# A change to a kernel

A Trainium2 kernel in raw Bass. Each change is traced through the code before it is run; then its result is given, and at the end why.

## The inputs

The reference program's inputs, by name, type and shape:

~~~text
x: float32 [64, 32, 512]
cond_128: float32 [64, 128]
fside_S_0: float32 [32]
L0_cond_W0: float32 [128, 128]
L0_cond_b0: float32 [128]
L0_cond_W1: float32 [128, 128]
L0_cond_b1: float32 [128]
L0_cond_W2: float32 [128, 8]
L0_cond_b2: float32 [8]
L0_cond_weight: float32 [8, 32, 32, 1]
L0_cond_bias_k: float32 [8, 32]
L0_ffn_W_gate: float16 [1792, 512]
L0_ffn_W_up: float16 [1792, 512]
L0_ffn_W_down: float16 [512, 1792]
L1_cond_weight: float32 [32, 8, 9]
L1_cond_c_weight: float32 [32, 128]
L1_ffn_W_base: float32 [512, 512]
L1_ffn_b_base: float32 [512]
L1_ffn_W_router: float32 [8, 512]
L1_ffn_A_stack: float32 [8, 16, 512]
L1_ffn_B_stack: float32 [8, 512, 16]
L2_cond_W0: float32 [128, 128]
L2_cond_b0: float32 [128]
L2_cond_W1: float32 [128, 128]
L2_cond_b1: float32 [128]
L2_cond_W2: float32 [128, 8]
L2_cond_b2: float32 [8]
L2_cond_weight: float32 [8, 32, 32, 1]
L2_cond_bias_k: float32 [8, 32]
L2_ffn_router_weight: float32 [64, 512]
L2_ffn_router_bias: float32 [64]
L2_ffn_expert_bias: float32 [64, 512]
L3_cond_W0: float32 [128, 128]
L3_cond_b0: float32 [128]
L3_cond_W1: float32 [128, 128]
L3_cond_b1: float32 [128]
L3_cond_W2: float32 [128, 8]
L3_cond_b2: float32 [8]
L3_cond_weight: float32 [8, 32, 32, 1]
L3_cond_bias_k: float32 [8, 32]
L3_ffn_weight: float32 [512, 512]
L3_ffn_bias: float32 [512]
L3_ffn_gate_w: float32 [8, 512]
L3_ffn_in_channel_scale: float32 [8, 512]
L3_ffn_out_channel_scale: float32 [8, 512]
~~~

## The kernel

This version passes the check below. Parts that the changes do not touch are left out, as marked.

~~~python
from contextlib import ExitStack
import concourse.bass as bass
from concourse import mybir
F32 = mybir.dt.float32
F32R = mybir.dt.float32r
ALU = mybir.AluOpType
ACT = mybir.ActivationFunctionType
AX = mybir.AxisListType.X
P = 128
D = 512
S = D // P
ROWS = 32
NB = 64
TB = P // ROWS
NT = NB // TB
GT = 4
G = NT // GT
GB = GT * TB
TOK = GT * P
K = 8
HID = 128
FF = 1792
M = FF // P
E1, RANK, TOP1 = 8, 16, 2
LORA_SCALE = 32.0 / RANK
AR = E1 * RANK + E1
E2 = 64
LOWEST = -3.0e38
E3 = 8
NPAD = 96
QUAD = 32
TAPS, PAD = 9, 4
CB = 3
DT, CG = 4, 8
Q = ROWS // CG
WIN = 64
ds = bass.ds
def build(nc, A, out):
    ctx = ExitStack()
    with ctx:
        def sb(name, shape, dt=F32):
            return ctx.enter_context(nc.sbuf_tensor(name, shape, dt))
        def sem(name):
            return ctx.enter_context(nc.semaphore(name))
        def views(t, *widths):
            at, out = 0, []
            for w in widths:
                out.append(t[:, at:at + w])
                at += w
            return out
# ... lines 51 to 53 left out
        with ExitStack() as first:
            cS = [first.enter_context(nc.sbuf_tensor(f"cS{n}", [P, GT, D], F32)) for n in range(2)]
        c_hi = sb("c_hi", [P, S, TOK], F32R)
        c_lo = sb("c_lo", [P, S, TOK], F32R)
        with ExitStack() as first:
            def sb0(name, dt):
                return first.enter_context(nc.sbuf_tensor(name, [P, 2, TOK], dt))
            silu, hff, h_hi, h_lo = sb0("silu", F32), sb0("hff", F32), sb0("h_hi", F32R), sb0("h_lo", F32R)
        with ExitStack() as first:
            cS += [first.enter_context(nc.sbuf_tensor(f"cS{n}", [P, GT, D], F32)) for n in (2, 3)]
        c_hi_odd = sb("c_hi_odd", [P, S, TOK], F32R)
        c_lo_odd = sb("c_lo_odd", [P, S, TOK], F32R)
        agg = sb("agg", [P, 3, NT, ROWS])
# ... lines 67 to 71 left out
        with ExitStack() as early:
            pack_d = early.enter_context(nc.sbuf_tensor("pack_d", [P, 3 * HID + 3 * K], F32))
            h1 = early.enter_context(nc.sbuf_tensor("h1", [P, 3, NB], F32))
            h2 = early.enter_context(nc.sbuf_tensor("h2", [P, 3, NB], F32))
            att_m = early.enter_context(nc.sbuf_tensor("att_m", [NB, 3, NT * K], F32))
            strip2 = early.enter_context(nc.sbuf_tensor("strip2", [NB, TB, ROWS], F32))
            place2 = early.enter_context(nc.sbuf_tensor("place2", [NB, G, TB], F32))
            strip_sum = early.enter_context(nc.sbuf_tensor("strip_sum", [NB, 2, GT], F32))
            group_sum = early.enter_context(nc.sbuf_tensor("group_sum", [NB, 3, G], F32))
# ... lines 81 to 85 left out
        wk, kbias, bmask, ident, cwT = views(pack_c, 3 * K * ROWS, 3 * ROWS, TB, P, ROWS)
# ... lines 87 to 95 left out
        ones = sb("ones", [P, P])
# ... lines 97 to 99 left out
        with ExitStack() as first:
            wl0 = first.enter_context(nc.sbuf_tensor("wl0", [P, M, 2 * S * P + D], F32R))
# ... lines 102 to 106 left out
        with ExitStack() as first:
            def sb1(name, shape):
                return first.enter_context(nc.sbuf_tensor(name, shape, F32))
# ... lines 110 to 120 left out
        lgT2 = sb("lgT2", [P, 2 * P])
        lgT = lgT2[:, 0:P]
        wr2 = sb("wr2", [P, S, NPAD])
        wr3 = sb("wr3", [P, S, NPAD])
        small2 = sb("small2", [P, E2])
        rbT, tsum = small2[:, 0:1], small2[:, GT:2 * GT]
        eb2 = sb("eb2", [P, D])
# ... lines 128 to 134 left out
        y_dram = nc.dram_tensor("y_dram", (2, NB, ROWS * S, WIN), F32).ap()
        w_dram = nc.dram_tensor("w_dram", (ROWS, S, CB * P), F32).ap()
        x_dram = nc.dram_tensor("x_dram", (NB * ROWS, D), F32).ap()
        bias_dram = nc.dram_tensor("bias_dram", (NB, 4, ROWS), F32).ap()
        ps = ctx.enter_context(nc.psum_tensor("ps", [P, 8, 512], F32))
        def bank(i):
            return ps[:, i, :]
        def halves(g):
            return (c_hi_odd, c_lo_odd) if g % 2 else (c_hi, c_lo)
# ... lines 144 to 146 left out
        def bias_of(l, g):
            return bias_odd if l == 3 and g % 2 else bias_bc[:]
        def bias_ready(l, g):
            if l < 3:
                return s_bias_bc[l], 16 * (g + 1)
            return (s_bias3_odd if g % 2 else s_bias3_even), 16 * (g // 2 + 1)
        early_x = stg[:].rearrange("p q b n -> p (q b n)")
        def xT(g):
            if g < 2:
                return early_x[:, g * GT * D:(g + 1) * GT * D].rearrange("p (b n) -> p b n", b=TB)
            return xs[:] if g == 2 else osc[:]
        def blk_of(l, g):
            return blk_odd if l == 3 and g % 2 else blk
        exps3, shares3 = [bank(4)[:, n * P:n * P + GT * E3].rearrange("p (j e) -> p j e", e=E3) for n in (2, 3)]
        def cT3(g):
            return xs if g % 2 else cT
# ... lines 163 to 200 left out
        s_cond_mm = [sem(f"s_cond_mm{i}") for i in range(4)]
        s_cT = [sem(f"s_cT{i}") for i in range(4)]
        s_product = [sem(f"s_product{i}") for i in range(4)]
        s_x_new = [sem(f"s_x_new{i}") for i in range(4)]
# ... lines 205 to 222 left out
        s_router2 = sem("s_router2")
        s_shifted2 = sem("s_shifted2")
        s_exp2 = sem("s_exp2")
# ... lines 226 to 235 left out
        s_cS = sem("s_cS")
        s_c_turned = sem("s_c_turned")
        s_lgT2 = sem("s_lgT2")
# ... lines 239 to 255 left out
        s_scaled_lo_even = sem("s_scaled_lo_even")
        s_scaled_lo_odd = sem("s_scaled_lo_odd")
        s_bias3 = [sem(f"s_bias3_{g}") for g in range(G)]
        s_rescaled = sem("s_rescaled")
        s_tail = sem("s_tail")
        s_out = sem("s_out")
        block = ctx.enter_context(nc.Block())
        COND = {0: 0, 2: 1, 3: 2}
        UPPER = [4, 5, 6, 7]
        ORDER3 = (3, 0, 1, 2)
        MIXED2 = 4 * (G - 1) + 4 * G
        LOADS23 = 16 * 8
        def order2(g):
            return tuple((max(g - 1, 0) + n) % GT for n in range(GT))
        def base2(g):
            return GT if g == 0 else 0
        def experts_bank(g, j):
            return bank((5, 6, 7, g)[j])
        def cT2(g):
            return cS[G - 1] if g == 0 else cT
        HALVES = (slice(0, D // 2), slice(D // 2, D))
        STG = 16 * Q * DT
        WLOADS = 16 * 2 * CB * Q
        LOADS1 = 16 * 10
        @block.sync
        def _(sp):
            xd = A["x"].rearrange("(j p) n -> p j n", p=P)
            od = out.rearrange("(j p) n -> p j n", p=P)
            sp.dma_start(pack_a[:], A["pack_a"]).then_inc(s_pack_a, 16)
            sp.dma_start(pack_d[:], A["pack_d"]).then_inc(s_pack_d, 16)
            sp.dma_start(pack_c[:], A["pack_c"]).then_inc(s_pack_c, 16)
            sp.dma_start(xs[:], xd[:, 0:GT, :]).then_inc(s_staged[0], 16)
            def bias(l, g):
                if l == 3 and g == 0:
                    sp.wait_ge(s_cT[1], G * S)
                elif l == 3 and g == 1:
                    for r in range(2):
                        sp.wait_ge(s_y[r], 16 * 2 * G)
                elif l == 3:
                    sp.wait_ge(s_cT[3], (g - 1) * S)
                elif l > 0 or g > 0:
                    before, done = (l, g * S) if g else (l - 1, G * S)
                    sp.wait_ge(s_cT[before], done)
                src = bias_dram[g * GB:(g + 1) * GB, l, :].unsqueeze(0).broadcast_to([P, GB, ROWS])
                dst = bias_of(l, g).rearrange("p (b o) -> p b o", o=ROWS)
                sp.dma_start(dst, src).then_inc(bias_ready(l, g)[0], 16)
            def regroup(g):
                for r in range(2):
                    sp.wait_ge(s_y[r], 16 * 2 * (g + 1))
                if g:
                    sp.wait_ge(s_cond_mm[1], g * Q)
                for dt in range(DT):
                    at = 2 - (dt + 1) // 2
                    for q in range(Q):
                        src = y_dram[(dt + 1) % 2, g * GB:(g + 1) * GB, q * P // Q:(q + 1) * P // Q, :]
                        sp.dma_start(stg[dt * ROWS:(dt + 1) * ROWS, q, :, at:at + WIN],
                                     src.rearrange("b p c -> p b c")).then_inc(s_staged[1], 16)
            def put_back(g):
                for j in range(g * GT, (g + 1) * GT):
                    sp.wait_ge(s_parted, j + 1)
                    dst = y_dram[:, j * TB:(j + 1) * TB].rearrange("h b (c s) n -> (b c) h (s n)", s=S)
                    sp.dma_start(dst, halves_x[:, j % 2].rearrange("p h s c -> p h (s c)")).then_inc(s_y[j % 2], 16)
            def spill(g):
                sp.wait_ge(s_x_new[1], GT * (g + 1))
                dst = x_dram[g * TOK:(g + 1) * TOK].rearrange("(j p) n -> p j n", p=P)
                sp.dma_start(dst, x_all[:, g * GT:(g + 1) * GT, :]).then_inc(s_x_dram[g], 16)
            def fetch(g):
                sp.wait_ge(s_x_dram[g], 16)
                if g == 0:
                    sp.wait_ge(s_cond_mm[1], G * Q)
                if g == 2:
                    sp.wait_ge(s_cond_mm[0], G * S)
                for j in range(GT):
                    src = x_dram[(g * GT + j) * P:(g * GT + j + 1) * P].rearrange("(b i) n -> i b n", b=TB)
                    sp.dma_start(xT(g)[j * ROWS:(j + 1) * ROWS], src).then_inc(s_xT[g], 16)
            sp.wait_ge(s_btab, 2)
            sp.dma_start(bias_dram, btab[:]).then_inc(s_bias_dram, 16)
# ... lines 333 to 344 left out
            for g in range(1, G):
                bias(0, g)
                sp.wait_ge(s_cond_mm[0], g * S)
                sp.dma_start(xs[:], xd[:, g * GT:(g + 1) * GT, :]).then_inc(s_staged[0], 16)
                put_back(g - 1)
# ... lines 350 to 354 left out
            for n in range(4):
                at, h, to = n * ROWS, n // 2, n % 2
                rows = slice(h * WIN + to, (h + 1) * WIN, 2)
                for dst, src in ((war, "war"), (wbase, "wbase")):
                    sp.dma_start(dst[at:at + ROWS], A[src][rows]).then_inc(s_weights1, 16)
            for dst, src in ((bbase, "bbase"), (wlb, "wlb")):
                sp.dma_start(dst[:], A[src]).then_inc(s_weights1, 16)
# ... lines 362 to 370 left out
            for h in range(2):
                sp.dma_start(rbT[h * E2:(h + 1) * E2], A["rb2"][0:1, :].rearrange("o e -> e o")).then_inc(s_weights23, 16)
            regroup(3)
            bias(1, 3)
# ... lines 375 to 397 left out
            def weights(m0, m1):
                for m in range(m0, m1):
                    pool.dma_start(wl0[:, m, :], A["wl0"][m]).then_inc(s_slice[m], 16)
            chain = [0]
            def step(ins):
                chain[0] += 1
                ins.then_inc(s_pool_step, 1)
                pool.wait_ge(s_pool_step, chain[0])
            def mix(i, q):
                a = att_bc[:, i, q * GT * K:(q + 1) * GT * K].rearrange("p (j k) -> p j k", k=K)
                step(pool.tensor_tensor(prod[:], a.unsqueeze(3).broadcast_to([P, GT, K, ROWS]),
                                        wk[:, i].unsqueeze(1).broadcast_to([P, GT, K, ROWS]), ALU.mult))
                for n in (4, 2):
                    step(pool.tensor_tensor(prod[:, :, 0:n], prod[:, :, 0:n], prod[:, :, n:2 * n], ALU.add))
                step(pool.tensor_tensor(agg[:, i, q * GT:(q + 1) * GT], prod[:, :, 0], prod[:, :, 1], ALU.add))
            def split_c(g):
                for s in (0, 2):
                    pool.wait_ge(s_c_hi, S * g + s + 1)
                    pool.tensor_tensor(c_lo[:, s], cT[:, s], c_hi[:, s].bitcast(F32), ALU.subtract).then_inc(s_c_lo_even, 1)
# ... lines 417 to 430 left out
            def mask(o, a, b, op):
                built[0] += 1
                pool.tensor_tensor(o, a, b, op).then_inc(s_masks2, 1)
                pool.wait_ge(s_masks2, built[0])
# ... lines 435 to 463 left out
            def part(g):
                pool.wait_ge(s_x_new[0], GT * (g + 1))
                for j in range(g * GT, (g + 1) * GT):
                    if j >= 2:
                        pool.wait_ge(s_y[j % 2], 16 * (j // 2))
                    pool.tensor_copy(halves_x[:, j % 2],
                                     x_all[:, j, :].rearrange("p (s c h) -> p h s c", s=S, h=2)).then_inc(s_parted, 1)
# ... lines 471 to 474 left out
            def base_bias(g):
                for j in range(g * GT, (g + 1) * GT):
                    pool.tensor_tensor(x_all[:, j, :], x_all[:, j, :], bbase[:], ALU.add).then_inc(s_base_bias, 1)
# ... lines 478 to 497 left out
            def add_scaled(g):
                pool.wait_ge(s_x_new[2], GT * (g + 1))
                pool.wait_ge(s_cS_scaled, GT * (g + 1))
                pool.dma_start(x_all[:, g * GT:(g + 1) * GT, :], cS[g][:], accum_op=ALU.add).then_inc(s_cS_added[g], 16)
            for g in range(G):
                add_scaled(g)
            def split_x(g):
                hi, lo = halves(g)
                if g == 1:
                    pool.wait_ge(s_cS_added[3], 16)
                for s in (0, 2):
                    pool.wait_ge(s_scaled_hi, S * g + s + 1)
                    pool.tensor_tensor(lo[:, s], cT3(g)[:, s], hi[:, s].bitcast(F32), ALU.subtract).then_inc(s_scaled_lo_even, 1)
            def bias_3(g):
                pool.wait_ge(s_cond_mm[3], S * (g + 1))
                pool.dma_start(x_all[:, g * GT:(g + 1) * GT, :], A["bias3"].unsqueeze(1).broadcast_to([P, GT, D]),
                               accum_op=ALU.add).then_inc(s_bias3[g], 16)
            def finish_3(g, js):
                pool.wait_ge(s_bias3[g], 16)
                for j in js:
                    pool.wait_ge(s_rescaled, g * GT + j + 1)
                    xg = x_all[:, g * GT + j, :]
                    pool.tensor_tensor(xg, xg, t1[:, j], ALU.add).then_inc(s_x_new[3], 1)
# ... lines 521 to 536 left out
        def _(pe):
            def mm(o, l, r, start=True, stop=True):
                return pe.matmul(o, l, r, start=start, stop=stop)
            def cols(j):
                return slice(j * P, (j + 1) * P)
# ... lines 542 to 566 left out
            def nothing():
                pass
            def cond_chunk(l, g, s, b):
                for j in range(GT):
                    x = x_all[:, g * GT + j, cols(s)] if l == 3 else xs[:, j, cols(s)]
                    ins = mm(bank(b)[:, cols(j)], x, blk_of(l, g)[:, j])
                ins.then_inc(s_cond_mm[l], 1)
            def cond(l, g, banks, before):
                if l == 3:
                    pe.wait_ge(s_cS_added[g], 16)
                else:
                    pe.wait_ge(s_staged[l], 16 * (g + 1))
                pe.wait_ge(s_blk[l], g + 1)
                for s, b in enumerate(banks):
                    before[s]()
                    cond_chunk(l, g, s, b)
            def gate_up(g, m):
# ... lines 584 to 588 left out
                for u, done in ((0, s_gate), (1, s_up)):
# ... lines 590 to 593 left out
                    for c, s in passes:
                        if arriving and c is c_hi:
                            pe.wait_ge(s_c_hi, S * g + s + 1)
                        if arriving and c is c_lo:
                            pe.wait_ge(s_c_lo_odd if s % 2 else s_c_lo_even, 2 * g + s // 2 + 1)
                        first, last = s == 0 and c is c_hi, s == S - 1 and c is c_lo
                        ins = mm(bank(b + u), wl0[:, m, cols(u * S + s)], c[:, s], first, last)
                    ins.then_inc(done, 1)
            def down(g, m):
                pe.wait_ge(s_h_lo, g * M + m + 1)
                w = wl0[:, m, 2 * S * P:2 * S * P + D]
                for j in range(GT):
                    mm(bank(j), h_hi[:, m % 2, cols(j)], w, start=m == 0, stop=False)
                    ins = mm(bank(j), h_lo[:, m % 2, cols(j)], w, start=False, stop=m == M - 1)
                    if m == M - 1:
                        ins.then_inc(s_product[0], 1)
            def conv(g, q):
                if q == 0:
                    pe.wait_ge(s_staged[1], STG * (g + 1))
                for h in range(2):
                    ins = mm(bank(4 + q)[h * WIN:(h + 1) * WIN].rearrange("p (b a) -> p b a", a=ROWS),
                             wconv[:, q].rearrange("p t r o -> p (t r o)"),
                             stg[:, q, :, 1 + h * ROWS:1 + (h + 1) * ROWS])
                ins.then_inc(s_cond_mm[1], 1)
            def layer0(g, more):
                for m in range(M):
# ... lines 620 to 635 left out
            for ready, js in ((s_blk_half, (0, 1)), (s_blk[0], (2, 3))):
                pe.wait_ge(ready, 1)
                for s in range(S):
                    for j in js:
                        ins = mm(bank(4 + s)[:, cols(j)], xs[:, j, cols(s)], blk[:, j])
                    if 3 in js:
                        ins.then_inc(s_cond_mm[0], 1)
            pe.wait_ge(s_attT, 2)
            for l, i in COND.items():
# ... lines 645 to 653 left out
            def lora_a_router(g):
                pe.wait_ge(s_weights1, LOADS1)
                pe.wait_ge(s_cT[1], GT * g + GT)
                for j in range(GT):
                    for s in range(S):
                        ins = mm(bank(4 + j)[:, 0:AR], cT[:, s, cols(j)], war[:, s], s == 0, s == S - 1)
                ins.then_inc(s_lora_a, 1)
            def base(g, js, chunks=range(S)):
                for j in js:
                    for s in chunks:
                        mm(bank(j), cT[:, s, cols(j)], wbase[:, s], s == 0, False)
            def turn_hm(g, b):
                for j in range(GT):
                    ins = pe.transpose(bank(b)[:, cols(j)], hm[:, j], ident)
                ins.then_inc(s_hm_turned, 1)
            def lora_b(g):
                pe.wait_ge(s_hmT, g + 1)
                for j in range(GT):
                    mm(bank(j), hmT[:, cols(j)], wlb[:], False, True).then_inc(s_product[1], 1)
            def layer1(g):
                base(g, range(GT))
                pe.wait_ge(s_hm, g + 1)
                for q in range(Q - 1):
                    conv(g + 1, q)
                pe.wait_ge(s_turned1, Q * (g + 1) + 1)
                turn_hm(g, 4)
                conv(g + 1, Q - 1)
                lora_b(g)
                lora_a_router(g + 1)
                pe.wait_ge(s_x_new[1], GT * (g + 1))
            def mix_rows(g, places):
                for n in places:
                    j = order2(g)[n]
                    at = slice(j * ROWS, (j + 1) * ROWS)
                    if g == 1:
                        pe.wait_ge(s_x_new[1], GT * (G - 1) + j + 1)
                    if g >= 2 and n == GT - 1:
                        pe.wait_ge(s_x_new[2], GT * (g - 1))
                    for b in range(TB):
                        ins = mm(bank(base2(g) + j)[b * ROWS:(b + 1) * ROWS], agg[at, 1, g * GT + b], xT(g)[at, b])
                    ins.then_inc(s_cond_mm[2], 1)
            def turn_c(g, places=range(GT)):
                for n in places:
                    j = order2(g)[n]
                    pe.wait_ge(s_cS, GT * g + n + 1)
                    for s in range(S):
                        ins = pe.transpose(bank(base2(g) + j)[:, cols(s)], cS[g][:, j, cols(s)], ident)
                    ins.then_inc(s_c_turned, 1)
            def router2(g):
                pe.wait_ge(s_cT[2], GT * (g + 1))
                for s in range(S):
                    c = cT2(g)[:, s].rearrange("p (a h n) -> p h a n", a=2, h=2)
                    for h in range(2):
                        ins = mm(bank(4)[h * E2:(h + 1) * E2, 0:2 * P], wr2[:, s, 0:E2], c[:, h], s == 0, s == S - 1)
                ins.then_inc(s_router2, 1)
            def turn_logits2(g):
                pe.wait_ge(s_lgT2, g + 1)
                for a in range(2):
                    ins = pe.transpose(bank(4)[:, (2 + a) * P:(3 + a) * P], lgT2[:, cols(a)], ident)
                ins.then_inc(s_logits2, 1)
            def turn_weights(g):
                pe.wait_ge(s_wcat, g + 1)
                for a in range(2):
                    ins = pe.transpose(bank(4)[:, cols(a)], wcat[:, 2 * a:2 * a + 2].rearrange("p j e -> p (j e)"), ident)
                ins.then_inc(s_wcat_turned, 1)
            def experts2(g, a):
                pe.wait_ge(s_wT2, g + 1)
                for h in range(2):
                    e = slice(h * E2, (h + 1) * E2)
                    mm(experts_bank(g, 2 * a + h), wT2[e, cols(a)], eb2[e]).then_inc(s_product[2], 1)
            def last1(g):
                base(g, (0, 1))
                pe.wait_ge(s_hm, g + 1)
                turn_hm(g, 3)
                pe.wait_ge(s_xT[0], 16 * GT)
                pe.wait_ge(s_pool_step, MIXED2)
                mix_rows(0, range(GT))
                base(g, (2,))
                turn_c(0)
                pe.wait_ge(s_hmT, g + 1)
                base(g, (3,), (0, 1))
                pe.wait_ge(s_weights23, LOADS23)
                router2(0)
                base(g, (3,), (2,))
                turn_logits2(0)
                base(g, (3,), (3,))
                lora_b(g)
                turn_weights(0)
                pe.wait_ge(s_xT[1], 16 * GT)
                mix_rows(1, (0, 1))
                experts2(0, 0)
                mix_rows(1, (2, 3))
                turn_c(1)
            def layer2(g):
                if g:
                    turn_c(g + 1, (0, 1))
                    pe.wait_ge(s_x_new[2], GT * g)
                    mm(bank(7), ones[:], eb2[:])
                    turn_c(g + 1, (2, 3))
                    turn_weights(g)
                    experts2(g, 0)
                pe.wait_ge(s_cT[2], GT * (g + 1) + 1)
                experts2(g, 1)
                router2(g + 1)
                if g + 2 < G:
                    pe.wait_ge(s_xT[g + 2], 16 * GT)
                    mix_rows(g + 2, (0, 1, 2))
                turn_logits2(g + 1)
                if g + 2 < G:
                    mix_rows(g + 2, (3,))
            def last2(g):
                pe.wait_ge(s_cS_added[0], 16)
                pe.wait_ge(s_blk[3], 1)
                for s in ORDER3:
                    if s == ORDER3[-1]:
                        pe.wait_ge(s_x_new[2], GT * g)
                    cond_chunk(3, 0, s, s)
                turn_weights(g)
                experts2(g, 0)
                pe.wait_ge(s_cT[3], 1)
                experts2(g, 1)
                router3(0)
            def router3(g):
                pe.wait_ge(s_cT[3], S * (g + 1))
                for s in range(S):
                    for j in range(GT):
                        ins = mm(bank(4)[j * QUAD:(j + 1) * QUAD, 0:P], wr3[:, s, 0:QUAD], cT3(g)[:, s, cols(j)],
                                 s == 0, s == S - 1)
                ins.then_inc(s_router3, 1)
            def turn_logits3(g):
                pe.wait_ge(s_lgT3, g + 1)
                pe.transpose(bank(4)[:, P:2 * P], lgT, ident).then_inc(s_logits3, 1)
            def sign_product(g, j, chunks=range(S)):
                hi, lo = halves(g)
# ... lines 788 to 792 left out
                for part, s in passes:
                    if j == 0 and part is hi:
                        pe.wait_ge(s_scaled_hi, S * g + s + 1)
                    if j == 0 and part is lo:
                        pe.wait_ge(s_scaled_lo_odd if s % 2 else s_scaled_lo_even, 2 * g + s // 2 + 1)
                    first, last = s == 0 and part is hi, s == S - 1 and part is lo
                    ins = mm(bank(j), part[:, s, cols(j)], sgn[:, s], first, last)
                if last:
                    ins.then_inc(s_product[3], 1)
            def turn_routing(g):
                pe.wait_ge(s_rcat, g + 1)
                for j in range(GT):
                    ins = pe.transpose(bank(5)[:, cols(j)], rcat[:, j], ident)
                ins.then_inc(s_rcat_turned, 1)
            def in_scales(g):
                pe.wait_ge(s_wT3, g + 1)
                for s in range(S):
                    mm(bank(4 + s), in_w[:, cols(s)], wT[:]).then_inc(s_in_scale, 1)
            def out_scales(g, js=range(GT)):
                for j in js:
                    if g == 0:
                        pe.wait_ge(s_cT[3], S + j + 1)
                    if g:
                        pe.wait_ge(s_rescaled, GT * (g - 1) + j + 1)
                    mm(bank(j), wT[:, cols(j)], out_w[:]).then_inc(s_out_scale, 1)
            def cond3(g, second):
                free = [(lambda s=s: pe.wait_ge(s_scaled, S * (g - 1) + s + 1)) for s in range(S)]
                cond(3, g, UPPER, [free[0], lambda: (second(), free[1]()), free[2], free[3]])
            lora_a_router(0)
            pe.wait_ge(s_x_new[0], G * GT)
            with pe.Fori(0, G - 1) as g:
                layer1(g)
# ... lines 825 to 830 left out
            for s in range(S):
                if s == S - 1:
                    pe.wait_ge(s_x_new[2], NT)
                cond_chunk(3, 1, s, s)
                if s == 0:
# ... lines 836 to 874 left out
        def _(act):
            def copy(o, i):
                return act.activation(o, i, ACT.Copy)
# ... lines 878 to 881 left out
            for n, dst in enumerate((h1, h2)):
                for i in range(3):
                    at = 3 * n + i
                    act.wait_ge(s_mlp, at + 1)
                    act.activation(dst[:, i], bank(at)[:, 0:NB], ACT.Gelu, bias=net_b[:, at:at + 1]).then_inc(s_gelu, 1)
            act.wait_ge(s_att, 3)
            act.activation(att[:], att[:], ACT.Exp).then_inc(s_aexp, 1)
# ... lines 889 to 898 left out
            def split_c(g):
                for s in range(S):
                    act.wait_ge(s_cT[0], S * g + s + 1)
                    copy(c_hi[:, s], cT[:, s]).then_inc(s_c_hi, 1)
            def layer0(g, more):
                for m in range(M):
                    n = g * M + m
                    act.wait_ge(s_gate, n + 1)
                    act.activation(silu[:, m % 2], bank(4 + 2 * (m % 2)), ACT.Silu).then_inc(s_silu, 1)
                    act.wait_ge(s_h, n + 1)
                    copy(h_hi[:, m % 2], hff[:, m % 2]).then_inc(s_h_hi, 1)
                if more:
                    split_c(g + 1)
# ... lines 912 to 917 left out
            layer0(G - 1, False)
            def exp(s_ready, s_done, g, width):
                act.wait_ge(s_ready, g + 1)
                act.activation(ex[:, :, 0:width], lg[:, :, 0:width], ACT.Exp).then_inc(s_done, 1)
            for g in range(G):
                exp(s_shifted1, s_exp1, g, E1)
                act.wait_ge(s_hm_turned, g + 1)
                copy(hmT[:], bank(4 if g < G - 1 else 3)).then_inc(s_hmT, 1)
                if g == 2:
                    act.wait_ge(s_weights23, LOADS23)
                    act.wait_ge(s_product[0], G * GT)
                    for dst, src in ((in_w, inc3), (out_w, outc3)):
                        copy(dst[:], src[:]).then_inc(s_w_hi, 1)
                    act.activation(sgn[:], wsg[:], ACT.Sign).then_inc(s_w_hi, 1)
            def rows_out(g, places):
                for n in places:
                    j = order2(g)[n]
                    act.wait_ge(s_cond_mm[2], GT * g + n + 1)
                    act.activation(cS[g][:, j], bank(base2(g) + j), ACT.Identity,
                                   bias=biasN[:, g * GT + j:g * GT + j + 1]).then_inc(s_cS, 1)
            def layer2(g):
                act.wait_ge(s_router2, g + 1)
                act.activation(lgT2[:], bank(4)[:, 0:2 * P], ACT.Identity, bias=rbT).then_inc(s_lgT2, 1)
                if 0 < g < G - 1:
                    rows_out(g + 1, (0, 1))
                exp(s_shifted2, s_exp2, g, E2)
                if 0 < g < G - 1:
                    rows_out(g + 1, (2, 3))
                act.wait_ge(s_wcat_turned, g + 1)
                copy(wT2[:], bank(4)[:, 0:2 * P]).then_inc(s_wT2, 1)
                if g == 0:
                    rows_out(1, range(GT))
                act.wait_ge(s_share, g + 1)
                act.wait_ge(s_c_turned, GT * (g + 1))
                for j in range(GT):
                    act.activation(cS[g][:, j], cS[g][:, j], ACT.Copy, scale=stat[:, 3, j:j + 1]).then_inc(s_cS_scaled, 1)
            act.wait_ge(s_biasN, 1)
            rows_out(0, range(GT))
            for g in range(G):
                layer2(g)
            for g in range(G):
                act.wait_ge(s_router3, g + 1)
                copy(lgT, bank(4)[:, 0:P]).then_inc(s_lgT3, 1)
                act.wait_ge(s_shifted3, g + 1)
                act.activation(exps3, lg[:, :, 0:E3], ACT.Exp).then_inc(s_exp3, 1)
                act.wait_ge(s_rcat_turned, g + 1)
                copy(wT[:], bank(5)).then_inc(s_wT3, 1)
                def high(n):
                    act.wait_ge(s_scaled, S * g + n + 1)
                    if g == 1 and n == 0:
                        act.wait_ge(s_cS_added[2], 16)
                    copy(halves(g)[0][:, n], cT3(g)[:, n]).then_inc(s_scaled_hi, 1)
                def out_scale(j):
                    act.wait_ge(s_out_scale, GT * g + j + 1)
                    copy(osc[:, j], bank(j)).then_inc(s_osc, 1)
# ... lines 973 to 983 left out
        def _(dve):
            def tt(o, a, b, op):
                return dve.tensor_tensor(o, a, b, op)
            dve.memset(scrap[:], 0.0).then_inc(s_set, 1)
            dve.memset(ones[:], 1.0).then_inc(s_set, 1)
            flat = att[:].rearrange("b i k -> b (i k)")
            dve.wait_ge(s_pack_b, 16)
            dve.wait_ge(s_mlp, 9)
            tt(flat, bank(6)[0:NB, 0:3 * K], b2, ALU.add).then_inc(s_att, 1)
            dve.wait_ge(s_att, 1)
            dve.tensor_reduce(st0[:, 0], att[:], AX, ALU.max).then_inc(s_att, 1)
            dve.wait_ge(s_att, 2)
            tt(att[:], att[:], st0[:, 0].unsqueeze(2).broadcast_to([NB, 3, K]), ALU.subtract).then_inc(s_att, 1)
# ... lines 997 to 1012 left out
            for n in range(2):
# ... lines 1014 to 1018 left out
                dve.wait_ge(s_mix0, 2 * n + 1)
                dve.tensor_reduce(agg[:, 0, js], prod0[:, js].rearrange("p j k o -> p j o k"), AX, ALU.add).then_inc(s_mix0, 1)
                dve.wait_ge(s_mix0, 2 * n + 2)
                half = [P, GT // 2, TB, ROWS]
                tt(blk[:, js].rearrange("p j (b o) -> p j b o", b=TB), agg[:, 0, js].unsqueeze(2).broadcast_to(half),
                   bmask.unsqueeze(1).unsqueeze(3).broadcast_to(half), ALU.mult).then_inc(s_blk_half if n == 0 else s_blk[0], 1)
            def cond(l, g, banks):
                dve.wait_ge(*bias_ready(l, g))
                for s in range(S):
                    dve.wait_ge(s_cond_mm[l], S * g + s + 1)
                    tt(cT[:, s], bank(banks[s]), bias_bc[:], ALU.add).then_inc(s_cT[l], 1)
            def cond1(g):
                def turn(q):
                    dve.wait_ge(s_cond_mm[1], Q * g + q + 1)
                    if q >= 2:
                        dve.wait_ge(s_cT[1], Q * g + q - 1)
                    dve.transpose(tr[:, q % 2], bank(4 + q)).then_inc(s_turned1, 1)
                def add(q):
                    dve.wait_ge(s_turned1, Q * g + q + 1)
                    t = tr[:, q % 2].rearrange("p (b s o) -> p s b o", s=S, o=CG)
                    v = bias_bc[:].rearrange("p (b o) -> p b o", o=ROWS)[:, :, q * CG:(q + 1) * CG]
                    o = cT[:].rearrange("p s (b o) -> p s b o", o=ROWS)[:, :, :, q * CG:(q + 1) * CG]
                    tt(o, t, v.unsqueeze(1).broadcast_to([P, S, GB, CG]), ALU.add).then_inc(s_cT[1], 1)
                dve.wait_ge(s_bias_bc[1], 16 * (g + 1))
                for two in ((0, 1), (2, 3)):
                    for q in two:
                        turn(q)
                    for q in two:
                        add(q)
            def residual(l, g, js=range(GT)):
                for j in js:
                    dve.wait_ge(s_product[l], GT * g + j + 1)
                    xt = x_all[:, ds(g * GT + j, 1), :]
                    tt(xt, xt, bank(j).unsqueeze(1), ALU.add).then_inc(s_x_new[l], 1)
            def split_c(g):
                for s in (1, 3):
                    dve.wait_ge(s_c_hi, S * g + s + 1)
                    tt(c_lo[:, s], cT[:, s], c_hi[:, s].bitcast(F32), ALU.subtract).then_inc(s_c_lo_odd, 1)
# ... lines 1057 to 1078 left out
            def bc(v, n):
                return v.unsqueeze(2).broadcast_to([P, GT, n])
            def alone():
                dve.memset(scrap[:], 0.0)
            def linker(base, per, g):
                n = [0]
                def link(ins, apart=False):
                    n[0] += 1
                    ins.then_inc(s_dve_step, 1)
                    dve.wait_ge(s_dve_step, base + per * g + n[0])
                    if apart:
                        alone()
                link.count = n
                return link
# ... lines 1093 to 1095 left out
            def route1(g):
                link = linker(0, PER1, g)
                e, c = ex[:, :, 0:E1], lg[:, :, 0:E1]
                head = ps[:, 4:8, E1 * RANK:AR]
                dve.wait_ge(s_lora_a, g + 1)
                link(dve.tensor_reduce(stat[:, 0], head, AX, ALU.max))
                tt(c, head, bc(stat[:, 0], E1), ALU.subtract).then_inc(s_shifted1, 1)
                dve.wait_ge(s_exp1, g + 1)
                alone()
                for j in range(GT):
                    ins = dve.max(m8[:, j], ex[:, j, 0:E1])
                link(ins)
                link(dve.tensor_copy(t8[:, :, 0:TOP1], m8[:, :, 0:TOP1]), True)
                for j in range(GT):
                    ins = dve.match_replace(rest[:, j, 0:E1], t8[:, j], ex[:, j, 0:E1], 0.0)
                link(ins)
                link(tt(stat[:, 1], m8[:, :, 0], m8[:, :, 1], ALU.add))
                link(tt(c, e, rest[:, :, 0:E1], ALU.subtract))
                link(dve.reciprocal(stat[:, 2], stat[:, 1]))
                link(dve.tensor_scalar(stat[:, 2], stat[:, 2], LORA_SCALE, None, ALU.mult))
                link(tt(c, c, bc(stat[:, 2], E1), ALU.mult))
                assert link.count[0] == PER1
                h = ps[:, 4:8, 0:E1 * RANK].rearrange("p j (e r) -> p j e r", r=RANK)
                tt(hm[:].rearrange("p j (e r) -> p j e r", r=RANK), h,
                   c.unsqueeze(3).broadcast_to([P, GT, E1, RANK]), ALU.mult).then_inc(s_hm, 1)
            dve.memset(t8[:], -1.0).then_inc(s_set, 1)
            dve.wait_ge(s_set, 3)
            with dve.Fori(0, G - 1) as g:
                route1(g)
                cond1(g + 1)
                dve.wait_ge(s_base_bias, GT * (g + 1))
                residual(1, g)
            def store_c(g):
                for n, j in enumerate(order2(g)):
                    dve.wait_ge(s_c_turned, GT * g + n + 1)
                    dve.tensor_copy(cT2(g)[:, :, j * P:(j + 1) * P],
                                    bank(base2(g) + j).rearrange("p (s n) -> p s n", s=S)).then_inc(s_cT[2], 1)
            route1(G - 1)
            store_c(0)
            def route2(g):
                link = linker(before2, PER2, g)
                lt = bank(4)[:, 2 * P:4 * P].rearrange("p (j e) -> p j e", j=GT)
                dve.wait_ge(s_logits2, g + 1)
                for j in range(GT):
                    ins = dve.max(m8[:, j], lt[:, j])
                link(ins, True)
                tt(lg[:], lt, bc(m8[:, :, 0], E2), ALU.subtract).then_inc(s_shifted2, 1)
                for j in range(GT):
                    ins = dve.match_replace(rest[:, j], m8[:, j], lt[:, j], LOWEST)
                link(ins)
                if g:
                    dve.wait_ge(s_cS_scaled, GT * g)
                dve.wait_ge(s_exp2, g + 1)
                for j in range(GT):
                    ins = dve.scalar_tensor_tensor(wcat[:, j], rest[:, j], LOWEST, ex[:, j], ALU.is_equal, ALU.mult,
                                                   accum_out=tsum[:, j:j + 1])
                ins.then_inc(s_wcat, 1)
                link(dve.tensor_reduce(stat[:, 1], ex[:], AX, ALU.add))
                link(dve.reciprocal(stat[:, 2], stat[:, 1]))
                dve.wait_ge(s_wcat, g + 1)
                tt(stat[:, 3], tsum, stat[:, 2], ALU.mult).then_inc(s_share, 1)
                assert link.count[0] == PER2
            def final2(g):
                for j in range(GT):
                    dve.wait_ge(s_product[2], GT * g + j + 1)
                    xt = x_all[:, g * GT + j, :]
                    dve.scalar_tensor_tensor(xt, experts_bank(g, j), stat[:, 2, j:j + 1], xt, ALU.mult,
                                             ALU.add).then_inc(s_x_new[2], 1)
            def cond3(g, chunks):
                dve.wait_ge(*bias_ready(3, g))
                for n, (s, b) in enumerate(chunks):
                    dve.wait_ge(s_cond_mm[3], S * g + n + 1)
                    tt(cT3(g)[:, s], bank(b), bias_of(3, g), ALU.add).then_inc(s_cT[3], 1)
            for g in range(G):
                route2(g)
# ... lines 1171 to 1197 left out
            def scale_in(g, chunks):
                for s in chunks:
                    dve.wait_ge(s_in_scale, S * g + s + 1)
                    tt(cT3(g)[:, s], cT3(g)[:, s], bank(4 + s), ALU.mult).then_inc(s_scaled, 1)
            def split_x(g, s):
                hi, lo = halves(g)
                if g == 1:
                    dve.wait_ge(s_cS_added[3], 16)
                dve.wait_ge(s_scaled_hi, S * g + s + 1)
                tt(lo[:, s], cT3(g)[:, s], hi[:, s].bitcast(F32), ALU.subtract).then_inc(s_scaled_lo_odd, 1)
            def scale_out(g, js):
                for j in js:
                    dve.wait_ge(s_product[3], GT * g + j + 1)
                    if g:
                        dve.wait_ge(s_x_new[3], GT * (g - 1) + j + 1)
                    tt(t1[:, j], osc[:, j], bank(j), ALU.mult).then_inc(s_rescaled, 1)
            for g in range(G):
# ... lines 1215 to 1232 left out
            for h, n in enumerate(HALVES):
                dve.wait_ge(s_product[3], NT + h)
                if h == 0:
                    dve.wait_ge(s_x_new[3], NT - GT)
                tt(t1[:, GT - 1, n], osc[:, GT - 1, n], bank(GT - 1 + h)[:, n], ALU.mult).then_inc(s_rescaled, 1)
            dve.wait_ge(s_bias3[G - 1], 16)
# ... lines 1239 to 1241 left out
def kernel(**inputs):
# ... lines 1243 to 1246 left out
    def cols(a):
        return a.reshape(*a.shape[:-1], P, S).swapaxes(-1, -2).reshape(a.shape)
    def rows(a):
        return a.reshape(P, S, a.shape[-1])
    def everywhere(a):
        return np.broadcast_to(a, (P, *a.shape))
    conds = ("L0_cond_", "L2_cond_", "L3_cond_")
    def nets(what):
        return [v[c + what] for c in conds]
    def padded(a, n):
        o = np.zeros((*a.shape[:-1], n), a.dtype)
        o[..., :a.shape[-1]] = a
        return o
    b2 = np.broadcast_to(np.concatenate([v[c + "b2"] for c in conds]), (NB, 3 * K))
    wk = np.stack([np.tile(v[c + "weight"][..., 0].transpose(2, 0, 1), (TB, 1, 1)) for c in conds], 1)
    kbias = np.stack([np.tile(v[c + "bias_k"], (NT, 1)) for c in conds], 1)
# ... lines 1263 to 1276 left out
    def four(a):
        o = np.zeros((4, P // 4, a.shape[1]), a.dtype)
        o[:, :a.shape[0]] = a
        return o.reshape(P, -1)
# ... lines 1281 to 1283 left out
    def beside(*parts):
        return np.concatenate([a.reshape(a.shape[0], -1) for a in parts], 1)
    a_r = np.concatenate([v["L1_ffn_A_stack"].reshape(E1 * RANK, D), v["L1_ffn_W_router"]])
    host = {
# ... lines 1288 to 1296 left out
        "eb2": np.tile(cols(v["L2_ffn_expert_bias"]), (2, 1)),
# ... lines 1298 to 1303 left out
    for name, a in host.items():
        a = np.ascontiguousarray(a)
        arrays["in_" + name] = a
        aps[name] = nc.dram_tensor("in_" + name, a.shape, mybir.dt.from_np(a.dtype), kind="ExternalInput").ap()
    out = nc.dram_tensor("out_x", (NB * ROWS, D), F32, kind="ExternalOutput").ap()
# ... lines 1309 to 1313 left out
~~~

## The check

Each version is built for the chip and then run in the instruction-level simulator with its race detector on. The run must end, and the outputs must be finite and agree with the reference within bounds. A version can fail by a data race, a semaphore race, a deadlock, NaN or inf, wrong values, a read of memory that it has not written, or a refusal by the build. The simulator fills memory that was never written with NaN and refuses most reads of bytes that still belong to an earlier tile. The race detector takes semaphore waits and drains, with what follows from them, as order. Queue order serves between TensorE's matmuls and transposes, except in the row-tile case below; on another engine it does not order a compute instruction's write after an earlier compute instruction's read, whatever the distance. It also counts as data races, when nothing orders them, two engines on one PSUM bank and 32-partition quadrant, reads included; two matmuls from different row tiles of one tiling mode into one bank and quadrant; and two Pool instructions in which different Q7 cores both read or both write the same 16 partitions, the cores being counted from each operand's start partition. A wait on an engine's compute instruction covers its earlier compute instructions. Most reads of SBUF or PSUM bytes last written under another tensor's name are refused, padding included.

## Change 1, to the kernel above

~~~diff
--- before.py
+++ after.py
@@ -265,12 +265,12 @@
         ORDER3 = (3, 0, 1, 2)
         MIXED2 = 4 * (G - 1) + 4 * G
         LOADS23 = 16 * 8
-        def order2(g):
-            return tuple((max(g - 1, 0) + n) % GT for n in range(GT))
-        def base2(g):
-            return GT if g == 0 else 0
+        ROW_BANKS = ((4, 5, 6, 7), (0, 1, 2, 3), (1, 2, 3, 5), (2, 3, 5, 6))
+        EXPERT_BANKS = ((5, 6, 7, 0), (6, 7, 0, 1), (7, 0, 1, 2), (5, 6, 7, 3))
+        def rows_bank(g, j):
+            return bank(ROW_BANKS[g][j])
         def experts_bank(g, j):
-            return bank((5, 6, 7, g)[j])
+            return bank(EXPERT_BANKS[g][j])
         def cT2(g):
             return cS[G - 1] if g == 0 else cT
         HALVES = (slice(0, D // 2), slice(D // 2, D))
@@ -681,31 +681,30 @@
                 lora_b(g)
                 lora_a_router(g + 1)
                 pe.wait_ge(s_x_new[1], GT * (g + 1))
-            def mix_rows(g, places):
-                for n in places:
-                    j = order2(g)[n]
+            def mix_rows(g):
+                for j in range(GT):
                     at = slice(j * ROWS, (j + 1) * ROWS)
                     if g == 1:
                         pe.wait_ge(s_x_new[1], GT * (G - 1) + j + 1)
-                    if g >= 2 and n == GT - 1:
-                        pe.wait_ge(s_x_new[2], GT * (g - 1))
+                    if g >= 2 and j == GT - 1:
+                        pe.wait_ge(s_x_new[2], GT * (g - 2) + 1)
                     for b in range(TB):
-                        ins = mm(bank(base2(g) + j)[b * ROWS:(b + 1) * ROWS], agg[at, 1, g * GT + b], xT(g)[at, b])
+                        ins = mm(rows_bank(g, j)[b * ROWS:(b + 1) * ROWS], agg[at, 1, g * GT + b], xT(g)[at, b])
                     ins.then_inc(s_cond_mm[2], 1)
-            def turn_c(g, places=range(GT)):
-                for n in places:
-                    j = order2(g)[n]
-                    pe.wait_ge(s_cS, GT * g + n + 1)
+            def turn_c(g, js=range(GT)):
+                for j in js:
+                    pe.wait_ge(s_cS, GT * g + j + 1)
                     for s in range(S):
-                        ins = pe.transpose(bank(base2(g) + j)[:, cols(s)], cS[g][:, j, cols(s)], ident)
+                        ins = pe.transpose(rows_bank(g, j)[:, cols(s)], cS[g][:, j, cols(s)], ident)
                     ins.then_inc(s_c_turned, 1)
-            def router2(g):
-                pe.wait_ge(s_cT[2], GT * (g + 1))
+            def router2(g, a):
+                pe.wait_ge(s_cT[2], GT * g + 2 * a + 2)
                 for s in range(S):
-                    c = cT2(g)[:, s].rearrange("p (a h n) -> p h a n", a=2, h=2)
                     for h in range(2):
-                        ins = mm(bank(4)[h * E2:(h + 1) * E2, 0:2 * P], wr2[:, s, 0:E2], c[:, h], s == 0, s == S - 1)
-                ins.then_inc(s_router2, 1)
+                        ins = mm(bank(4)[h * E2:(h + 1) * E2, cols(a)], wr2[:, s, 0:E2], cT2(g)[:, s, cols(2 * a + h)],
+                                 s == 0, s == S - 1)
+                if a == 1:
+                    ins.then_inc(s_router2, 1)
             def turn_logits2(g):
                 pe.wait_ge(s_lgT2, g + 1)
                 for a in range(2):
@@ -727,46 +726,42 @@
                 turn_hm(g, 3)
                 pe.wait_ge(s_xT[0], 16 * GT)
                 pe.wait_ge(s_pool_step, MIXED2)
-                mix_rows(0, range(GT))
+                mix_rows(0)
                 base(g, (2,))
                 turn_c(0)
                 pe.wait_ge(s_hmT, g + 1)
                 base(g, (3,), (0, 1))
                 pe.wait_ge(s_weights23, LOADS23)
-                router2(0)
+                router2(0, 0)
+                router2(0, 1)
                 base(g, (3,), (2,))
                 turn_logits2(0)
                 base(g, (3,), (3,))
                 lora_b(g)
                 turn_weights(0)
                 pe.wait_ge(s_xT[1], 16 * GT)
-                mix_rows(1, (0, 1))
+                mix_rows(1)
                 experts2(0, 0)
-                mix_rows(1, (2, 3))
                 turn_c(1)
             def layer2(g):
                 if g:
-                    turn_c(g + 1, (0, 1))
-                    pe.wait_ge(s_x_new[2], GT * g)
-                    mm(bank(7), ones[:], eb2[:])
-                    turn_c(g + 1, (2, 3))
+                    turn_c(g + 1, (0, 1, 2))
                     turn_weights(g)
+                    turn_c(g + 1, (3,))
                     experts2(g, 0)
-                pe.wait_ge(s_cT[2], GT * (g + 1) + 1)
+                router2(g + 1, 0)
                 experts2(g, 1)
-                router2(g + 1)
+                router2(g + 1, 1)
+                turn_logits2(g + 1)
                 if g + 2 < G:
                     pe.wait_ge(s_xT[g + 2], 16 * GT)
-                    mix_rows(g + 2, (0, 1, 2))
-                turn_logits2(g + 1)
-                if g + 2 < G:
-                    mix_rows(g + 2, (3,))
+                    mix_rows(g + 2)
             def last2(g):
                 pe.wait_ge(s_cS_added[0], 16)
                 pe.wait_ge(s_blk[3], 1)
                 for s in ORDER3:
-                    if s == ORDER3[-1]:
-                        pe.wait_ge(s_x_new[2], GT * g)
+                    if s in EXPERT_BANKS[g - 1]:
+                        pe.wait_ge(s_x_new[2], GT * (g - 1) + EXPERT_BANKS[g - 1].index(s) + 1)
                     cond_chunk(3, 0, s, s)
                 turn_weights(g)
                 experts2(g, 0)
@@ -929,30 +924,34 @@
                     for dst, src in ((in_w, inc3), (out_w, outc3)):
                         copy(dst[:], src[:]).then_inc(s_w_hi, 1)
                     act.activation(sgn[:], wsg[:], ACT.Sign).then_inc(s_w_hi, 1)
-            def rows_out(g, places):
-                for n in places:
-                    j = order2(g)[n]
-                    act.wait_ge(s_cond_mm[2], GT * g + n + 1)
-                    act.activation(cS[g][:, j], bank(base2(g) + j), ACT.Identity,
+            def rows_out(g, js=range(GT)):
+                for j in js:
+                    act.wait_ge(s_cond_mm[2], GT * g + j + 1)
+                    act.activation(cS[g][:, j], rows_bank(g, j), ACT.Identity,
                                    bias=biasN[:, g * GT + j:g * GT + j + 1]).then_inc(s_cS, 1)
             def layer2(g):
                 act.wait_ge(s_router2, g + 1)
                 act.activation(lgT2[:], bank(4)[:, 0:2 * P], ACT.Identity, bias=rbT).then_inc(s_lgT2, 1)
-                if 0 < g < G - 1:
-                    rows_out(g + 1, (0, 1))
-                exp(s_shifted2, s_exp2, g, E2)
-                if 0 < g < G - 1:
-                    rows_out(g + 1, (2, 3))
+                if g:
+                    if g + 1 < G:
+                        rows_out(g + 1, (0,))
+                    exp(s_shifted2, s_exp2, g, E2)
+                    if g + 1 < G:
+                        rows_out(g + 1, (1, 2))
+                else:
+                    exp(s_shifted2, s_exp2, g, E2)
                 act.wait_ge(s_wcat_turned, g + 1)
                 copy(wT2[:], bank(4)[:, 0:2 * P]).then_inc(s_wT2, 1)
                 if g == 0:
-                    rows_out(1, range(GT))
+                    rows_out(1)
+                elif g + 1 < G:
+                    rows_out(g + 1, (3,))
                 act.wait_ge(s_share, g + 1)
                 act.wait_ge(s_c_turned, GT * (g + 1))
                 for j in range(GT):
                     act.activation(cS[g][:, j], cS[g][:, j], ACT.Copy, scale=stat[:, 3, j:j + 1]).then_inc(s_cS_scaled, 1)
             act.wait_ge(s_biasN, 1)
-            rows_out(0, range(GT))
+            rows_out(0)
             for g in range(G):
                 layer2(g)
             for g in range(G):
@@ -1126,10 +1125,10 @@
                 dve.wait_ge(s_base_bias, GT * (g + 1))
                 residual(1, g)
             def store_c(g):
-                for n, j in enumerate(order2(g)):
-                    dve.wait_ge(s_c_turned, GT * g + n + 1)
+                for j in range(GT):
+                    dve.wait_ge(s_c_turned, GT * g + j + 1)
                     dve.tensor_copy(cT2(g)[:, :, j * P:(j + 1) * P],
-                                    bank(base2(g) + j).rearrange("p (s n) -> p s n", s=S)).then_inc(s_cT[2], 1)
+                                    rows_bank(g, j).rearrange("p (s n) -> p s n", s=S)).then_inc(s_cT[2], 1)
             route1(G - 1)
             store_c(0)
             def route2(g):
~~~

### Trace

**Step 1. The diff by hunk.**
- Tables: `ROW_BANKS` and `EXPERT_BANKS` replace `order2`, `base2` and `(5, 6, 7, g)`.
- `mix_rows`: plain order j = 0..3, banks from `ROW_BANKS`, and wait `s_x_new[2] >= GT*(g-2)+1` at j = 3 for g >= 2.
- `turn_c`: same banks, plain order, wait on `s_cS`.
- `router2(g, a)`: bank 4 in two column halves, wait `s_cT[2] >= 4g+2a+2`; `s_router2` rises only at a == 1.
- `last1`: `router2` twice; all of `mix_rows(1)` before `experts2(0, 0)`.
- `layer2` (PE): the `s_x_new[2]` wait and the `ones` by `eb2` matmul into bank 7 go; the order changes.
- `last2`: a wait per chunk on `s_x_new[2]`.
- ACT `rows_out` and `layer2`: parts (0), (1, 2), (3) around `exp` and the `wT2` copy.
- DVE `store_c`: plain order, new banks.

**Step 2. DVE order for layer 2.** The body of `for g in range(G): route2(g)` is largely left out. The old PE code waited `s_cT[2] >= 4(g+1)+1` before `experts2(g, 1)`, and `final2(g)` needs all four products, so `store_c(g+1)` must precede `final2(g)`. `final2(g)` reads `stat[:, 2]`, which `route2(g+1)` rewrites, so `final2(g)` precedes `route2(g+1)`. The order is `route2(g)`, `store_c(g+1)`, `final2(g)`.

**Step 3. last1, banks 4 to 7 and 0 to 3.** Rows of g = 0 use banks 4..7. `router2(0, 0)` waits for 2, so `store_c(0)` has finished reading bank 4 (j = 0) and bank 5; DVE may still read 6 and 7, which this router does not touch. `router2(0, 1)` waits for 4, so banks 5 and 6 are free for `experts2(0, 0)`.

`mix_rows(1)` writes banks 0..3. Each j waits `s_x_new[1] >= 12+j+1`, after the residual's read of bank j. Could the early j = 2, 3 block `experts2(0, 0)` for ever? `lora_b(3)` supplies `s_product[1]` before it, and the residual needs no expert product. No cycle.

**Step 4. Halved router groups.** For a = 0 the outputs are `bank(4)[0:64, 0:128]` and `[64:128, 0:128]`, K = 128, accumulated over s = 0..3. Does the a = 1 start destroy them? The Trainium skill's PSUM page says a first matmul clears bits, not data, over bank and written quadrants. The a = 0 groups are already closed, and the h groups sit in different quadrants. Tokens: `cols(2a+h)` lands at column block a, the same map as the old `(a h n)` view. `s_router2` on the last matmul covers a = 0, since matmuls complete in program order.

For `router2(g+1, 0)`, does bank 4 still have readers? `experts2(g, 0)` has waited `s_wT2 >= g+1`, so ACT's read of columns 0:256 is over. `turn_weights(g)` waited `s_wcat >= g+1`, later than DVE's logits reads. DVE meanwhile writes other columns of `cT`. Clean.

**Step 5. layer2(0).** `router2(1, 0)` waits 6: j = 0, 1 of g = 1 are stored, so banks 0 and 1 are free. `experts2(0, 1)` writes 7 and 0; bank 7 was freed at 4. `router2(1, 1)` waits 8, freeing 2 and 3. `turn_logits2(1)` needs `s_lgT2` = 2; ACT reaches it after `rows_out(1)` and scaling, needing `s_share` 1 and `s_c_turned` 4, both available.

`mix_rows(2)` writes 1, 2, 3, then 5. Bank 5 held expert (0, 0). The wait is `s_x_new[2] >= 1`, exactly `final2(0)` j = 0. DVE reaches that after `store_c(1)`, so it comes.

**Step 6. layer2(1), with the removed wait.** What frees banks 6, 7 and 0, which held experts (0,1), (0,2), (0,3)? `experts2(1, 0)` writes 6 and 7 after `turn_weights(1)`, which waits `s_wcat >= 2`. That DVE increment follows `final2(0)`, and a wait on an engine's compute instruction covers its earlier compute instructions. The removed wait is replaced by this one.

`turn_c(2, (0, 1, 2))` waits `s_cS` 9, 10, 11. ACT gives 9 before `exp` and 10, 11 after it, with no need for `s_wcat_turned`. Then `turn_weights(1)` lets ACT copy `wT2` and do j = 3, giving 12 for `turn_c(2, (3,))`. The two orders agree.

`experts2(1, 1)` writes 0 and 1. Bank 1 held rows (2, 0); `router2(2, 0)` waits 10, after its store (9). Bank 0 is covered by `s_wcat`. `mix_rows(3)` writes 2, 3, 5 after `s_cT[2] >= 12`, then bank 6 after `s_x_new[2] >= 5`, the read of expert (1, 0).

**Step 7. layer2(2).** `turn_c(3)` uses 2, 3, 5, 6 with `s_cS` 13..16. `experts2(2, 0)` writes 7 and 0, experts (1,1) and (1,2), read by `final2(1)` and covered by `s_wcat >= 3`. `experts2(2, 1)` writes 1 and 2: bank 1 by the same cover, bank 2 by `s_cT[2] >= 14`. `router2(3, 1)` waits 16. There is no `mix_rows(4)`.

**Step 8. last2(3).** `EXPERT_BANKS[2]` is (7, 0, 1, 2). Chunk 3 goes to bank 3, rows (3, 1), freed by 16. Chunks 0, 1, 2 wait 10, 11, 12, the reads of experts (2,1), (2,2), (2,3). `experts2(3, 0)` writes 5 and 6, free at 16. `experts2(3, 1)` writes 7, already read at 9, and 3, read by the first cond add through `s_cT[3] >= 1`. The final bank set equals the old one, so layer 3 starts as before.

**Step 9. Row tiles.** Mixing uses a different 32-row tile per j but a different bank too. Reuse across groups changes tile (bank 1: tile 1, then tile 0; bank 5: tile 3, then tile 2), and each reuse passes a semaphore from the bank's reader. Experts alternate 64-row tiles: bank 6 gets tile 1, then tile 0, with `s_wcat >= 2` between. Queue order alone carries none of these.

**Step 10. SBUF reuse.**
- `cS[3]` holds `cT2(0)`, and `rows_out(3)` comes after `router2(0, 1)` by a long semaphore chain.
- For g >= 1, `cT` is rewritten by `store_c(g+1)` after `route2(g)` saw `s_logits2`, which covers both halves of `router2(g)`.
- `lgT2` and `wT2` are rewritten only after later PE increments that cover their readers.
- In-place scaling of `cS[g]` still waits `s_c_turned >= 4(g+1)`.
- ACT at g = 3 skips every `rows_out`, so no index overruns.

**Step 11. Weighing.** The riskiest new access is `experts2(1, 0)` into banks 6 and 7 without the old `s_x_new[2]` wait. `pe.wait_ge(s_wcat, g + 1)` closes it, given the DVE order inferred in step 2. The second is `mix_rows(2)` into bank 5, closed by `GT * (g - 2) + 1`. Left-out DVE lines are the residual doubt. The forecast is that the version passes.

Verdict before the run: it passes the check (chance of passing: 88 in 100).

### Result

The version passed the check. It also gave the right result on a Trainium2 chip.

## Why change 1 passed

A near version failed with a data race:

~~~text
PsumBankConflict: PSUM bank conflict (core 0): Activation READ(ps) and the earlier PE WRITE(ps) both use PSUM bank 4, partitions 0-31, and nothing orders them: the earlier instruction is PE instruction #1670 and engine Activation is only synchronized with PE instructions through #1663.
Prior Instruction I-1693 :  PE Matmult out=[dt.float32@ps_set+2176:[[4096, 64], [1, 128]]] in=[dt.float32@cS3_set+1792:[[2048, 128], [1, 128]], dt.float32@wr2_set+288:[[384, 128], [1, 64]]] start_tensor_calc=False stop_tensor_calc=True tile_size=(128, 64) tile_position=(0, 0) 
[cut]
~~~

From that version to this one:

~~~diff
--- before.py
+++ after.py
@@ -704,8 +704,9 @@
                         ins = mm(bank(4)[h * E2:(h + 1) * E2, cols(a)], wr2[:, s, 0:E2], cT2(g)[:, s, cols(2 * a + h)],
                                  s == 0, s == S - 1)
-                ins.then_inc(s_router2, 1)
+                if a == 1:
+                    ins.then_inc(s_router2, 1)
             def turn_logits2(g):
+                pe.wait_ge(s_lgT2, g + 1)
                 for a in range(2):
-                    pe.wait_ge(s_lgT2, 2 * g + a + 1)
                     ins = pe.transpose(bank(4)[:, (2 + a) * P:(3 + a) * P], lgT2[:, cols(a)], ident)
                 ins.then_inc(s_logits2, 1)
@@ -930,8 +931,6 @@
                                    bias=biasN[:, g * GT + j:g * GT + j + 1]).then_inc(s_cS, 1)
             def layer2(g):
-                for a in range(2):
-                    act.wait_ge(s_router2, 2 * g + a + 1)
-                    act.activation(lgT2[:, a * P:(a + 1) * P], bank(4)[:, a * P:(a + 1) * P], ACT.Identity,
-                                   bias=rbT).then_inc(s_lgT2, 1)
+                act.wait_ge(s_router2, g + 1)
+                act.activation(lgT2[:], bank(4)[:, 0:2 * P], ACT.Identity, bias=rbT).then_inc(s_lgT2, 1)
                 if g:
                     if g + 1 < G:
~~~

The easiest place to break is bank 4, where `router2` is now issued in two column halves. The halves have disjoint columns but share one bank and its quadrants. `if a == 1:` before `ins.then_inc(s_router2, 1)` lets ACT's `act.wait_ge(s_router2, g + 1)` pass only after the second half. One activation then reads `bank(4)[:, 0:2 * P]`, and `pe.wait_ge(s_lgT2, g + 1)` holds the transposes back until it is done.

The near version incremented after each half, and ACT read half 0 after `2 * g + a + 1`, that is 1 for g = 0. The message fits: output offset 2176 is 4*512 + 128, so bank 4, a = 1. `wr2` offset 288 is 3*96, so s = 3. `cS3` offset 1792 is 3*512 + 256, so block 2, h = 0. That is the seventh matmul of the second half, matching PE #1670 against synchronization through #1663.

The deciding rule is stated by the message and the check, and the Trainium skill's PSUM page agrees: a PE write and an ACT read in one bank and quadrant need order, even at disjoint columns. That page reports an error and wrong reads on trn2. The near version on a chip: not run.

The other banks hold mainly through the `s_cT[2]`, `s_wcat` and `s_x_new[2]` waits, with `s_x_new[1]` for `mix_rows(1)` and `s_cT[3]` for bank 3 in `experts2(3, 1)`.

The trace in hindsight. The forecast was right. Step 4 decided it: "`s_router2` on the last matmul covers a = 0" is the line that keeps ACT out of bank 4, though the step did not spell out that an earlier read would conflict at disjoint columns. Step 11 ranked `experts2(1, 0)` as riskiest; its `s_wcat` cover also holds.

One phrase was loose: step 1 lists a wait per chunk in `last2`, but chunk 3 has none, since 3 is not in `EXPERT_BANKS[2]`; step 8 has it right. Recounted: router waits 2, 4, 6, 8, 10, 12, 14, 16; `mix_rows` waits 1 and 5; `last2` waits 10, 11, 12.

Step 2 inferred the DVE order from waits and `stat[:, 2]` because the loop body is left out; steps 5 to 8 lean on it. The pass is consistent with that order, and shows that this build meets no deadlock or reported race.

To carry over. When a PSUM result is split into column halves of one bank, check that the consumer on another engine waits for the last matmul of all halves, and that the next write to that bank waits for the consumer.
